# A change to a kernel

A Trainium2 kernel in Tile. Each change is traced through the code before it is run; then its result is given, and at the end why.

## The inputs

The reference program's inputs, by name, type and shape:

~~~text
x: float32 [1250, 1024]
src: int32 [20000]
dst: int32 [20000]
L0_gnn_ln_in_g: float32 [1024]
L0_gnn_ln_in_b: float32 [1024]
L0_gnn_W1: float32 [1024, 512]
L0_gnn_b1: float32 [512]
L0_gnn_W2: float32 [512, 256]
L0_gnn_b2: float32 [256]
L0_gnn_layer_Wa: float32 [3, 256, 256]
L0_gnn_layer_ba: float32 [3, 256]
L0_gnn_layer_Wb: float32 [3, 256, 256]
L0_gnn_layer_bb: float32 [3, 256]
L0_gnn_layer_ng: float32 [3, 256]
L0_gnn_layer_nb: float32 [3, 256]
L0_gnn_Wd1: float32 [256, 512]
L0_gnn_bd1: float32 [512]
L0_gnn_Wd2: float32 [512, 1024]
L0_gnn_bd2: float32 [1024]
L0_gnn_out_g: float32 [1024]
L0_gnn_out_b: float32 [1024]
L1_gnn_W_self0: float32 [1024, 1024]
L1_gnn_W_neigh0: float32 [1024, 1024]
L1_gnn_b0: float32 [1024]
L1_gnn_W_self1: float32 [1024, 1024]
L1_gnn_W_neigh1: float32 [1024, 1024]
L1_gnn_b1: float32 [1024]
~~~

## The kernel

This version passes the check below. Parts that the changes do not touch are left out, as marked.

~~~python
from contextlib import ExitStack
import numpy as np
import concourse.bass as bass
import concourse.tile as tile
from concourse import mybir
from concourse.masks import make_identity
from concourse._compat import with_exitstack
F32 = mybir.dt.float32
F32R = mybir.dt.float32r
BF16 = mybir.dt.bfloat16
F16 = mybir.dt.float16
I32 = mybir.dt.int32
AF = mybir.ActivationFunctionType
ALU = mybir.AluOpType
AX = mybir.AxisListType
PSUM = bass.MemoryType.PSUM
DRAM = bass.MemoryType.DRAM
P = 128
N = 1250
NG = 4
NN = N + NG
NT = 10
D = 1024
DH = 512
DB = 256
E = 20000
ET = (E + P - 1) // P
CAP = 4095
GT = 5
NGR = (ET + GT - 1) // GT
WIN = [(0, 16), (5, 21), (11, 31), (19, 39), (25, 51)]
GW, GWL = 50, 21
WMAX = 26
AW = NN + 16
CH = [(0, 418), (418, 418), (836, 418)]
NH = 5
NP = NT * P
HD = D // 2
CL = [(0, 384), (384, 512), (896, 358)]
CL_T = [(0, 3), (3, 7), (7, 10)]
PCH = [(0, 1), (2, 3), (4, 5), (6, 7), (8, 9)]
PW = 256
EPS = 1e-5
C_G, C_B, C_B1, C_BA, C_BD1 = 0, 8, 16, 20, 26
NVEC = 30
def gz(t):
    return P if t < NT - 1 else N - (NT - 1) * P + NG
def rz(t):
    return P if t < NT - 1 else N - (NT - 1) * P
@with_exitstack
def tile_gnn(ctx, tc, x, es, vecs, W1, W2, b2, Wa, Wb, bb, ng, nb, Wd1, Wd2, bd2, og, ob,
             Ws0, Wn0, b0l, Ws1, Wn1, b1l, out):
    nc = tc.nc
    V, S, G, T = nc.vector, nc.scalar, nc.gpsimd, nc.tensor
    dram = ctx.enter_context(tc.tile_pool(name="dram", bufs=1, space=DRAM))
    const = ctx.enter_context(tc.tile_pool(name="const", bufs=1))
    small = ctx.enter_context(tc.tile_pool(name="small", bufs=5))
    ring = ctx.enter_context(tc.tile_pool(name="ring", bufs=3))
    psp = tc.alloc_tile_pool(name="ps", bufs=4, space=PSUM, reuse_waits="tile")
    A_d = dram.tile([P, NT, NN], F32, name="A_d")
    A_g = dram.tile([P, NT, NN], F32, name="A_g")
    xg_d = dram.tile([NG, D], F32, name="xg_d")
    x1_d = dram.tile([NT, P, D], F32, name="x1_d")
    h1_d = dram.tile([NT, P, D], F32, name="h1_d")
    def bcast(ap, n):
        return bass.AP(tensor=ap.tensor, offset=ap.offset, ap=[[0, P], [1, n]])
    vec = const.tile([P, NVEC], F32, name="vec")
    ident = const.tile([P, P], F32, name="ident")
    epsc = const.tile([P, 1], F32, name="epsc")
    ones = const.tile([P, P], F32, name="ones")
    onesr = const.tile([2, P], F32R, name="onesr")
    def stats_to_rstd(mv, n):
        sd = small.tile([P, 1], F32, name="sd")
        S.activation(sd[:n], mv[:n, 1:2], AF.Sqrt, bias=epsc[:n])
        rs = small.tile([P, 1], F32, name="rs")
        V.reciprocal(rs[:n], sd[:n])
        return rs
    def bnstats(src, n, width):
        k = (width + 511) // 512
        st = small.tile([P, 2, 6], F32, name="st")
        for i in range(k):
            V.bn_stats(st[:n, i, :], src[:n, i * 512:min(width, i * 512 + 512)])
        mv = small.tile([P, 2], F32, name="mv")
        V.bn_aggr(mv[:n], st[:n, :k, :])
        return mv
    def mm3(ps, a_hi, a_lo, b_hi, b_lo, start, stop):
        T.matmul(ps, a_hi, b_hi, start=start, stop=False)
        T.matmul(ps, a_hi, b_lo, start=False, stop=False)
        T.matmul(ps, a_lo, b_hi, start=False, stop=stop)
    def pst(name, tag="ps", dt=F32):
        return psp.tile([P, 512], dt, name=name, tag=tag)
    def wraw():
        return ring.tile([P, 512], F32, name="wraw")
    def split_w(raw, hi, lo, eng=V):
        S.activation(hi, raw, AF.Copy)
        return eng.tensor_sub(lo, raw, hi.bitcast(F32))
    def inv_std(vs, n):
        sd = small.tile([P, 1], F32, name="sd")
        S.activation(sd[:n], vs[:n, 0:1], AF.Sqrt, bias=epsc[:n], scale=1.0 / D)
        rs = small.tile([P, 1], F32, name="rs")
        V.reciprocal(rs[:n], sd[:n])
        return rs
    def row_stats(src, n, s1, junk):
        nm = small.tile([P, 1], F32, name="nmm")
        V.tensor_scalar(nm[:n], s1[:n], -1.0 / D, None, ALU.mult)
        vs = small.tile([P, 1], F32, name="vs")
        S.activation(junk[:n], src[:n], AF.Square, bias=nm[:n], accum_out=vs[:n])
        return nm, inv_std(vs, n)
    def normalize(t_, n, nm, rs):
        nb_ = small.tile([P, 1], F32, name="nb_")
        V.tensor_mul(nb_[:n], nm[:n], rs[:n])
        S.activation(t_[:n], t_[:n], AF.Identity, bias=nb_[:n], scale=rs[:n])
    def relu_split(ps, w, bias, hi, lo, pool, width, act, eng=V):
        y = pool.tile([P, width], F32, name="ysp", tag="ysp", bufs=2)
        S.activation(y[:, :w], ps[:, :w], AF.Relu, bias=bias)
        if act:
            S.activation(hi, y[:, :w], AF.Copy)
        else:
            V.tensor_copy(hi, y[:, :w])
        eng.tensor_sub(lo, y[:, :w], hi.bitcast(F32))
    def load_x_rows(dst, t):
        n = rz(t)
        nc.sync.dma_start(dst[:n], x[t * P:t * P + n])
        if n < P:
            nc.sync.dma_start(dst[n:n + NG], xg_d)
    Ap = tc.alloc_tile_pool(name="A1", bufs=1, reuse_waits="tile")
    S1 = tc.alloc_tile_pool(name="S1", bufs=1, reuse_waits="tile")
    epsc0 = S1.tile([P, 1], F32, name="epsc0")
    est = S1.tile([P, 2 * NGR * GT + 3 * (NGR + 1) + 3 * GT], I32, name="est")
# ... lines 130 to 138 left out
    def fetch_x(t):
        xs[t] = S1.tile([P, D], F32, name=f"xs{t}", tag="xs", bufs=4)
        load_x_rows(xs[t], t)
# ... lines 142 to 144 left out
    zr = S1.tile([NP - NN, 64], F32, name="zr")
    G.memset(zr, 0.0)
    for dst in (xg_d, x1_d[NT - 1, gz(NT - 1):], h1_d[NT - 1, gz(NT - 1):]):
        k = dst.shape[0]
        nc.sync.dma_start(dst.rearrange("g (k c) -> g k c", c=64), zr[:k].unsqueeze(1).broadcast_to([k, D // 64, 64]))
# ... lines 150 to 153 left out
    def bn(t):
        st = small.tile([P, 2, 6], F32, name="st")
        for i in range(2):
            V.bn_stats(st[:, i], xs[t][:, i * 512:i * 512 + 512])
        return st
    def bn_mv(st, t):
        mv = small.tile([P, 2], F32, name="mv")
        V.bn_aggr(mv, st)
        return mv
    def bn_std(mv):
        sd = small.tile([P, 1], F32, name="sd")
        S.activation(sd, mv[:, 1:2], AF.Sqrt, bias=epsc)
        return mv, sd
    def bn_norm(t, mv, sd, cols=((0, D),)):
        rs = small.tile([P, 1], F32, name="rs")
        V.reciprocal(rs, sd)
        for lo, hi in cols:
            V.tensor_scalar(xs[t][:, lo:hi], xs[t][:, lo:hi], mv[:, 0:1], rs, ALU.subtract, ALU.mult)
            yield
    def warm_up(n):
        pw = pst("pw")
        for _ in range(n):
            T.matmul(pw[:, :256], iq[:, :P], iq[:, :256], start=True, stop=True)
    WA, WB = 0, 8
    order = {mybir.EngineType.DVE, mybir.EngineType.Activation, mybir.EngineType.Pool, mybir.EngineType.PE}
    with tc.high_priority(), tc.manual_schedule(engines=order):
        V.memset(epsc, EPS)
        S.activation(epsc0, epsc, AF.Sqrt)
        V.memset(ones, 1.0)
        iq = S1.tile([P, NT * WMAX], F16, name="iq")
        G.iota(iq, pattern=[[1, NT * WMAX]], base=1, channel_multiplier=0, allow_small_or_imprecise_dtypes=True)
        ir = S1.tile([P, P], BF16, name="ir")
        G.iota(ir, pattern=[[1, P]], base=0, channel_multiplier=0, allow_small_or_imprecise_dtypes=True)
        make_identity(nc, ident)
        dd, dn, blk = (S1.tile([P, NGR, GT], I32, name=nm_) for nm_ in ("dd", "dn", "blk"))
        va, vn = (S1.tile([P, NGR, GT], F32, name=nm_) for nm_ in ("va", "vn"))
        rp = S1.tile([P, NGR * GT, 2], BF16, name="rp")
        qp = S1.tile([P, NGR * GT, 2], F16, name="qp")
        q4 = S1.tile([P, NGR], F32, name="q4")
        vcnt = S1.tile([P, 1], F32, name="vcnt")
        anci = S1.tile([1, NGR + 1], I32, name="anci")
        ac, ad = (S1.tile([1, NGR + 1], F32, name=nm_) for nm_ in ("ac", "ad"))
        acnt = S1.tile([1, 2], F32, name="acnt")
# ... lines 197 to 206 left out
        V.scalar_tensor_tensor(va, vn, 1.0, va, ALU.mult, ALU.mult, accum_out=vcnt)
# ... lines 208 to 213 left out
        flf = S1.tile([1, 1], F32, name="flf")
        V.tensor_scalar(flf, pc[:1, 0:1], E + 2 * NGR + 0.5, None, ALU.is_lt)
        fli = S1.tile([1, 1], I32, name="fli")
        V.tensor_copy(fli, flf)
        warm_up(WB)
    def pairs(ap):
        return ap.unsqueeze(len(ap.shape)).broadcast_to(list(ap.shape) + [2])
# ... lines 221 to 233 left out
    cb = S1.tile([P, NGR], F32, name="cb")
    carry = {}
    def ln_x(t):
# ... lines 237 to 244 left out
        junk = S1.tile([P, D], BF16, name="junk", tag="junk", bufs=1)
        s1 = small.tile([P, 1], F32, name="s1")
# ... lines 247 to 249 left out
    pa = {}
    onehot = {}
    LOOK = 1
    def one_hots(g):
        k = min(GT, ET - g * GT)
        R = S1.tile([P, GT, P], BF16, name="R", tag="R", bufs=LOOK + 2)
# ... lines 256 to 258 left out
        Q = []
        for j in range(0, k, 2):
            n = min(2, k - j)
            m = NT * (WIN[j][1] - WIN[j][0])
            q = S1.tile([P, n, m], BF16, name=f"Q{j}", tag=f"Q{j}", bufs=LOOK + 2)
# ... lines 264 to 272 left out
    def edge_tile(e):
        g, j = divmod(e, GT)
        R, Q = onehot[g]
# ... lines 276 to 285 left out
        if g < NGR - 1:
            carry[g] = S1.tile([P, NT, 1], F32, name="carry", tag="carry", bufs=4)
# ... lines 288 to 292 left out
    def ahead(g):
        nonlocal n_oh
        while n_oh < min(NGR, g):
            one_hots(n_oh)
            n_oh += 1
    def some_edges(k):
        nonlocal n_ed
        for _ in range(k):
            ahead(n_ed // GT + LOOK + 1)
            if n_ed < ET:
                edge_tile(n_ed)
                n_ed += 1
    flag = nc.values_load(fli[0:1, 0:1], min_val=0, max_val=1)
    bases = []
    for g0, g1, top in ((1, NGR - 1, AW - GW), (NGR - 1, NGR, AW - GWL)):
        on = [nc.values_load_multi_w_load_instructions(
            anci[0:1, g0:g1], engines=[eng], min_val=0, max_val=top,
            skip_runtime_bounds_check_because="the bases are node numbers, limited above before the load")[1]
            for eng in (mybir.EngineType.Activation, mybir.EngineType.Pool)]
        bases += zip(*on)
    with tc.If(flag > 0):
        acc = Ap.tile([P, NT, AW], F32, name="acc", tag="A")
        V.memset(acc, 0.0)
        general_adjacency(tc, psp, acc[:, :, :N], (esrc, est[:, ne:2 * ne]), ident, ones, x, A_g, xg_d)
        A = Ap.tile([P, NT, AW], F32R, name="A", tag="A")
        nc.sync.dma_start(A.bitcast(F32)[:, :, :NN], A_g)
    hpool = tc.alloc_tile_pool(name="H", bufs=1, side="right", reuse_waits="tile")
    hf = [hpool.tile([P, 5, DB], F32, name=f"hf{i}") for i in range(2)]
    def new_h(i):
        return [[hpool.tile([P, 5, DB], F32R, name=f"h{i}{s}{j}", tag=f"h{s}{j}", bufs=2) for j in range(2)]
                for s in "hl"]
    B1 = tc.alloc_tile_pool(name="B1", bufs=1, side="right", reuse_waits="tile")
    W1h = B1.tile([P, 8, DH], F32R, name="w1h")
    W1l = B1.tile([P, 8, DH], F32R, name="w1l")
    b1c = const.tile([P, 4], F32, name="b1c")
    def fetch_W1(k):
        if k not in raws:
            if k < 7:
                raws[k] = B1.tile([P, DH], F32, name=f"w1r{k}", tag="yh" if k % 2 else "yl", bufs=2)
            else:
                raws[k] = wraw()
            nc.sync.dma_start(raws[k], W1[k * P:(k + 1) * P])
    def split_W1(k):
        raw = raws[k]
        split_w(raw, W1h[:, k], W1l[:, k], G)
    h0 = {}
    def new_h0(c):
        return [B1.tile([P, 8, PW + 2], F32R, name=f"h0{s}{c}", tag=f"h0{s}", bufs=2) for s in "hl"]
    def transpose_x(c, ks=(0, 2, 4, 6)):
        tiles = PCH[c]
        w = sum(gz(t) for t in tiles)
        if c not in h0:
            h0[c] = new_h0(c)
# ... lines 346 to 358 left out
    b2c = S1.tile([P, DB], F32, name="b2c")
    W2h, W2l = (hpool.tile([P, 4, DB], F32R, name=f"w2{s}", tag=f"h{s}0", bufs=2) for s in "hl")
    def load_W2():
        for i in range(2):
            raw = wraw().rearrange("p (k f) -> p k f", k=2)
            nc.sync.dma_start(raw, W2[i * 256:(i + 1) * 256].rearrange("(k p) f -> p k f", p=P))
            split_w(raw, W2h[:, 2 * i:2 * i + 2], W2l[:, 2 * i:2 * i + 2], G)
    yt = {}
    def y_chunk(c, f, per):
        w = sum(gz(t) for t in PCH[c])
        if f % 2 == 0:
            yt[c, f // 2] = (B1.tile([P, 2, PW], F32R, name="yh", tag="yh", bufs=2),
                             B1.tile([P, 2, PW], F32R, name="yl", tag="yl", bufs=2))
# ... lines 372 to 374 left out
        else:
            ps = pst("ps_y")
            fs = slice(f * P, f * P + P)
            for k in range(8):
                mm3(ps[:, :w], W1h[:, k, fs], W1l[:, k, fs], h0[c][0][:, k, :w], h0[c][1][:, k, :w],
                    k == 0, k == 7)
                some_edges((k + 1) * per // 8 - k * per // 8)
        relu_split(ps, w, b1c[:, f:f + 1], yh[:, f % 2, :w], yl[:, f % 2, :w], S1, PW, f % 2 == 0, V)
    hh, hl = new_h("i")
    def h_rows(t):
        n = gz(t)
        o = (t % 2) * P
        ps = pst("ps_h")
        for k in range(4):
            yh, yl = yt[t // 2, k // 2]
            mm3(ps[:n, :DB], yh[:, k % 2, o:o + n], yl[:, k % 2, o:o + n], W2h[:, k], W2l[:, k], k == 0, k == 3)
        i, j = t // 5, t % 5
        V.tensor_add(hf[i][:n, j], ps[:n, :DB], b2c[:n])
        S.activation(hh[i][:n, j], hf[i][:n, j], AF.Copy)
        G.tensor_sub(hl[i][:n, j], hf[i][:n, j], hh[i][:n, j].bitcast(F32))
    for k in range(3, 7):
        fetch_W1(k)
# ... lines 397 to 400 left out
    HEAD = 256
    with tc.manual_schedule(engines=order):
        std0 = bn_std(bn_mv(st0, 0))
        split_W1(0)
        std1 = bn_std(bn_mv(bn(1), 1))
        parts = [bn_norm(t, *std, ((0, HEAD), (HEAD, D))) for t, std in enumerate((std0, std1))]
        for part in 2 * parts:
            next(part)
        mv2 = bn_mv(bn(2), 2)
# ... lines 410 to 425 left out
        for k in range(8):
            for f in range(4):
                fs = slice(f * P, f * P + P)
                mm3(first[f][:, :PW + 2], W1h[:, k, fs], W1l[:, k, fs], h0[0][0][:, k], h0[0][1][:, k],
                    k == 0, k == 7)
            if k == 0:
# ... lines 432 to 452 left out
    NC = len(PCH)
    SLOTS = 13
# ... lines 455 to 476 left out
    WD2 = tc.alloc_tile_pool(name="WD2", bufs=1, reuse_waits="tile")
    asum = WD2.tile([P, NN], F32, name="asum", tag="wd2_3")
    C3 = tc.alloc_tile_pool(name="C3", bufs=1, reuse_waits="tile")
    bd2c, obc = (C3.tile([P, D], F32, name=nm_) for nm_ in ("bd2c", "obc"))
    B2 = tc.alloc_tile_pool(name="B2", bufs=1, side="right", reuse_waits="tile")
    identr = B2.tile([P, P], F32R, name="identr")
    V.tensor_copy(identr, ident)
    dg_d = dram.tile([P, NN], F32, name="dg_d")
    def degrees():
        for c0, w in CL:
            ps = pst("ps_d")
            T.matmul(ps[:, :w], ones, asum[:, c0:c0 + w], start=True, stop=True)
            V.tensor_scalar(asum[:, c0:c0 + w], ps[:, :w], -1.0, 1.0, ALU.add, ALU.max)
            nc.sync.dma_start(dg_d[:, c0:c0 + w], asum[:, c0:c0 + w])
    L = {}
    loads = {}
    def load_wab(i, eng=G):
        wh, wl = (B2.tile([P, 4, DB], F32R, name=f"wab{s}{i}", tag=f"w{i % 2}{s}") for s in "hl")
        for j, src in enumerate((Wa, Wb)):
            raw = wraw().rearrange("p (k f) -> p k f", k=2)
            nc.sync.dma_start(raw, src[i].rearrange("(k p) f -> p k f", p=P))
            split = split_w(raw, wh[:, 2 * j:2 * j + 2], wl[:, 2 * j:2 * j + 2], eng)
            loads["wab"] = split
        L[i] = dict(ps={}, w=(wh, wl))
    def begin_layer(i):
        ngc, nbc = (B2.tile([P, DB], F32, name=nm_, tag=nm_, bufs=1) for nm_ in ("ngc", "nbc"))
        bbr = wraw()[0:1, :DB]
        bbl = wraw()[0:1, :DB]
        bbc = B2.tile([2, DB], F32R, name="bbc", bufs=1)
        nc.sync.dma_start(bbr, bass.AP(tensor=bb.tensor, offset=bb.offset + i * DB, ap=[[DB, 1], [1, DB]]))
        split_w(bbr, bbc[0:1], bbl)
        nc.sync.dma_start(bbc[1:2].bitcast(F32), bbl)
        nc.sync.dma_start(ngc, bcast(ng[i], DB))
        loads["nb"] = nc.sync.dma_start(nbc, bcast(nb[i], DB))
        z = new_z(("zh", "zl")) + new_z(("z1h", "z1l")) if i else z_first + new_z(("z1h", "z1l"))
        L[i].update(vecs=(bbc, ngc, nbc), z=z)
    def new_z(names):
        return [[B2.tile([P, NN], F32R, name=f"{nm_}{k}", tag=f"{nm_}{k}") for k in range(2)] for nm_ in names]
    def agg(i, c, t0, t1, fs=(0, 1)):
        c0, w = CL[c]
        for f in fs:
            if t0 == 0:
                L[i]["ps"][c, f] = pst("ps_z", "pa")
            ps = L[i]["ps"][c, f]
            for t in range(t0, t1):
                n = gz(t)
                for s, hx in enumerate((hh, hl)):
                    T.matmul(ps[:, :w], hx[t // 5][:n, t % 5, f * P:(f + 1) * P], A[:n, t, c0:c0 + w],
                             start=(t == 0 and s == 0), stop=(t == NT - 1 and s == 1))
            if t1 == NT:
                zh, zl = L[i]["z"][:2]
                cs = slice(c0, c0 + w)
                S.activation(zh[f][:, cs], ps[:, :w], AF.Copy)
                V.tensor_sub(zl[f][:, cs], ps[:, :w], zh[f][:, cs].bitcast(F32))
    def z1_chunk(i, c):
        c0, w = CL[c]
        cs = slice(c0, c0 + w)
        zh, zl, z1h, z1l = L[i]["z"]
        wh, wl = L[i]["w"]
        for f in range(2):
            ps = pst("ps_z1")
            for k in range(2):
                mm3(ps[:, :w], wh[:, k, f * P:(f + 1) * P], wl[:, k, f * P:(f + 1) * P],
                    zh[k][:, cs], zl[k][:, cs], k == 0, k == 1)
            bias = vec[:, C_BA + 2 * i + f:C_BA + 2 * i + f + 1]
            relu_split(ps, w, bias, z1h[f][:, cs], z1l[f][:, cs], B2, 512, f == 0)
    def z2_rows(i, t, nh, nl):
# ... lines 544 to 552 left out
        z2 = B2.tile([P, DB], F32, name="z2", tag="z2", bufs=2)
# ... lines 554 to 563 left out
    def load_Wd1():
        wd1h, wd1l = (B2.tile([P, 2, DH], F32R, name=f"wd1{s}", tag=f"w1{s}") for s in "hl")
        wd1.extend((wd1h, wd1l))
        for k in range(2):
            raw = wraw()
            nc.sync.dma_start(raw, Wd1[k * P:(k + 1) * P])
            split_w(raw, wd1h[:, k], wd1l[:, k], G)
    def load_Wd2(k):
        both = WD2.tile([P, 2, D], F32R, name=f"wd2_{k}", tag=f"wd2_{k}")
        hi, lo = wd2[k] = both[:, 0], both[:, 1]
        for i in range(2):
            raw = wraw()
            fs = slice(i * 512, i * 512 + 512)
            nc.sync.dma_start(raw, Wd2[k * P:(k + 1) * P, fs])
            split_w(raw, hi[:, fs], lo[:, fs], G)
    z_first = new_z(("zh", "zl"))
    load_wab(1)
# ... lines 581 to 588 left out
    for i in range(3):
        nh, nl = new_h(i)
        def rows(*ts):
            for t in ts:
                z2_rows(i, t, nh, nl)
        z1_chunk(i, 0)
        z1_chunk(i, 1)
        rows(0, 1)
        agg(i, 2, 0, 5, (0,))
        rows(2, 3)
        agg(i, 2, 5, NT, (0,))
        if i == 1:
            degrees()
            load_Wd2(2)
        rows(4)
        agg(i, 2, 0, NT, (1,))
        rows(5, 6)
        if i == 2:
            break
        z1_chunk(i, 2)
        hh, hl = nh, nl
        agg(i + 1, 0, 0, 4)
        rows(7, 8, 9)
        begin_layer(i + 1)
        agg(i + 1, 1, 0, 4)
# ... lines 614 to 630 left out
    AD = Ap.tile([P, NT, AW], F32R, name="AD", tag="A")
# ... lines 632 to 634 left out
    hT_all = [[B2.tile([P, NN], F32R, name=f"hT{s}{f}", tag=f"{nm_}{f}") for f in range(2)]
              for s, nm_ in enumerate(("zh", "zl"))]
    def hidden_in(c):
        tiles = PCH[c]
        w = sum(gz(t) for t in tiles)
        if c:
            c0 = tiles[0] * P
            hT[c] = [[hT_all[s][f][:, c0:c0 + w] for f in range(2)] for s in range(2)]
        else:
            hT[c] = [[B2.tile([P, PW], F32R, name=f"hT{s}{f}") for f in range(2)] for s in range(2)]
# ... lines 645 to 652 left out
    def hidden(c):
        w = sum(gz(t) for t in PCH[c])
        th, tl = hT[c]
        for f in range(4):
            dh, dl = d1[c, f // 2]
            ps = pst("ps_d1")
            for k in range(2):
                mm3(ps[:, :w], wd1[0][:, k, f * P:(f + 1) * P], wd1[1][:, k, f * P:(f + 1) * P],
                    th[k][:, :w], tl[k][:, :w], k == 0, k == 1)
            relu_split(ps, w, vec[:, C_BD1 + f:C_BD1 + f + 1], dh[:, f % 2, :w], dl[:, f % 2, :w], B2, 512,
                       f % 2 == 0)
    urow, vrow, stat = {}, {}, {}
    def decode_mm(t, between=None):
# ... lines 666 to 668 left out
        for i in range(2):
            fs = slice(i * 512, i * 512 + 512)
            ps = pst("ps_dd")
            for k in range(4):
                dh, dl = d1[t // 2, k // 2]
                mm3(ps[:n], dh[:, k % 2, o:o + n], dl[:, k % 2, o:o + n], wd2[k][0][:, fs], wd2[k][1][:, fs],
                    k == 0, k == 3)
            res.append(ps)
            if between is not None and i == 0:
                transpose_x1(between)
        return res
    def decode_sum(t, res):
        n = gz(t)
        ut = urow[t]
        acc = small.tile([P, 2], F32, name="acc2")
        for i, ps in enumerate(res):
            fs = slice(i * 512, i * 512 + 512)
            V.scalar_tensor_tensor(ut[:n, fs], ps[:n], 1.0, ut[:n, fs], ALU.mult, ALU.add,
                                   accum_out=acc[:n, i:i + 1])
        s1 = small.tile([P, 1], F32, name="s1")
        V.tensor_add(s1[:n], acc[:n, 0:1], acc[:n, 1:2])
        stat[t] = row_stats(ut, n, s1, junk3)
    def decode_norms(t):
        n = gz(t)
        ut, vt = urow.pop(t), vrow[t]
        nm, rs = stat.pop(t)
        V.scalar_tensor_tensor(ut[:n], ut[:n], nm[:n], ogc[:n], ALU.add, ALU.mult)
        s2 = small.tile([P, 1], F32, name="s2")
        V.scalar_tensor_tensor(vt[:n], ut[:n], rs[:n], vt[:n], ALU.mult, ALU.add, accum_out=s2[:n])
        nm, rs = row_stats(vt, n, s2, ut)
        normalize(vt, n, nm, rs)
        nc.scalar.dma_start(x1_d[t, :n], vt[:n])
    for t in range(2):
        vrow[t] = hpool.tile([P, D], F32, name=f"vt{t}", tag=f"hl{t}", bufs=2)
        load_x_rows(vrow[t], t)
        urow[t] = hpool.tile([P, D], F32, name=f"ut{t}", tag=f"hh{t}", bufs=2)
        G.tensor_add(urow[t], vrow[t], bd2c)
        G.tensor_add(vrow[t], vrow[t], obc)
    def norm_consts(pool, *tags):
        ogc = pool.tile([P, D], F32, name="ogc", tag=tags[0])
        nc.sync.dma_start(ogc, bcast(og, D))
        return ogc, pool.tile([P, D], BF16, name="junk3", tag=tags[1])
    hidden_in(0)
    z1_chunk(2, 2)
    hidden(0)
    rows(7)
    hidden_in(1)
    rows(8)
    rows(9)
    ogc, junk3 = norm_consts(B2, "w0h", "w0l")
    res = decode_mm(0)
# ... lines 720 to 733 left out
    X1 = tc.alloc_tile_pool(name="X1", bufs=1, side="right", reuse_waits="tile")
    XT = X1.tile([P, 8, NP], F32, name="XT", tag="x")
    G.memset(XT[:, :, NN:], 0.0)
    WP = tc.alloc_tile_pool(name="WP", bufs=4, side="right", reuse_waits="tile")
    TQ = tc.alloc_tile_pool(name="TQ", bufs=4, side="right", reuse_waits="tile")
    QR = tc.alloc_tile_pool(name="QR", bufs=2, side="right", reuse_waits="tile")
    S3 = tc.alloc_tile_pool(name="S3", bufs=1, side="right", reuse_waits="tile")
    def decode_load(t):
        n = gz(t)
        vt = vrow[t] = S3.tile([P, D], F32, name="vt", tag="vt", bufs=4)
        if t < 2:
            nc.sync.dma_start(vt, x1_d[t])
            return
        load_x_rows(vt, t)
        ut = urow[t] = S3.tile([P, D], F32, name="ut", tag="ut", bufs=3)
        G.tensor_add(ut[:n], vt[:n], bd2c[:n])
        G.tensor_add(vt[:n], vt[:n], obc[:n])
    def transpose_x1(t):
        n = gz(t)
        vt = vrow.pop(t)
        for g in range(2):
            pt = pst("pt3", "pa").rearrange("p (k c) -> p k c", c=P)
            for k in range(4):
                kk = 4 * g + k
                T.transpose(pt[:, k, :n], vt[:n, kk * P:(kk + 1) * P], ident[:n, :n])
            S.activation(XT[:, 4 * g:4 * g + 4, t * P:t * P + n], pt[:, :, :n], AF.Copy)
    LAYER = [(Ws0, Wn0), (Ws1, Wn1)]
    COLS = {1: ((0, 0), (1, 1), 1), 2: ((0, 0), None, 0), 3: ((0, 1), (1, 1), -1), 4: ((1, 0), (0, 0), -1),
            5: ((1, 1), None, 0), 6: ((0, 0), (0, 1), 1), 7: ((1, 0), (1, 1), 1)}
    ROWS = {1: ((0, 0), (1, 1), ALU.add), 2: ((0, 1), (1, 1), ALU.add), 3: ((0, 0), None, None),
            4: ((1, 1), None, None), 5: ((0, 0), (1, 0), ALU.add), 6: ((0, 1), (0, 0), ALU.subtract),
            7: ((1, 0), (1, 1), ALU.subtract)}
    HN = NH * P
    stage = wraw
    def w_cols(i, M, k, slot, eng=G):
        a, b, sign = COLS[M]
        raw = stage()
        nc.sync.dma_start(raw, LAYER[i][a[0]][k * P:(k + 1) * P, a[1] * HD:(a[1] + 1) * HD])
        if b is not None:
            other = stage()
            nc.sync.dma_start(other, LAYER[i][b[0]][k * P:(k + 1) * P, b[1] * HD:(b[1] + 1) * HD])
            eng.tensor_tensor(raw, raw, other, ALU.add if sign > 0 else ALU.subtract)
        split_w(raw, slot[:, 0], slot[:, 1])
        return slot
    def w_slot():
        return WP.tile([P, 2, HD], F32R, name="w", tag="w")
    def t_rows(M, at):
        def part(which, half):
            return (MT if which else XT)[:, :, half * HN:(half + 1) * HN][at]
        a, b, op = ROWS[M]
        src = part(*a)
        shape = list(src.shape)
        if b is not None:
            other, src = src, QR.tile(shape, F32, name="traw", tag="raw")
            G.tensor_tensor(src, other, part(*b), op)
        if len(shape) == 2:
            both = TQ.tile([P, 2, HN], F32R, name="th", tag="t")
            hi, lo = both[:, 0], both[:, 1]
        else:
            hi, lo = (TQ.tile(shape, F32R, name=f"t{nm_}", tag="t") for nm_ in "hl")
        S.activation(hi, src, AF.Copy)
        V.tensor_sub(lo, src, hi.bitcast(F32))
        return hi, lo
    class Ahead:
        def __init__(self, make, todo):
            self.make, self.todo, self.made, self.n = make, todo, {}, 0
        def upto(self, n):
            while self.n < min(n, len(self.todo)):
                self.made[self.n] = self.make(*self.todo[self.n])
                self.n += 1
        def pop(self, n):
            return self.made.pop(n)
    def t_k(M, k):
        return t_rows(M, (slice(None), k))
    w3 = {}
    for t in (2, 3):
        decode_load(t)
    ogc, junk3 = norm_consts(S3, "ogc", "junk3")
    for t in (0, 1):
        decode_load(t)
    t3 = Ahead(t_k, [(3, k) for k in range(8)])
    for t in range(2, NT + 1):
        if t < NT:
            res = decode_mm(t, t - 3 if t >= 4 else None)
        if t == 2:
            transpose_x1(0)
        if t >= 3:
            decode_norms(t - 1)
        if t < NT:
            decode_sum(t, res)
            if t + 2 < NT:
                decode_load(t + 2)
        if t in (6, 7, 8, 9):
            w3[t - 6] = w_cols(0, 3, t - 6, w_slot(), V)
        if t in (7, 8, 9):
            t3.upto(t - 6)
    C3.release()
    WD2.release()
    Ap.release()
    Ap = tc.alloc_tile_pool(name="A2", bufs=1, reuse_waits="tile")
    R4 = tc.alloc_tile_pool(name="R4", bufs=1, reuse_waits="tile")
    psp.release()
    ps4 = tc.alloc_tile_pool(name="ps4", bufs=7, space=PSUM, reuse_waits="tile")
    def pst(name, tag="p"):
        return ps4.tile([P, 512], F32, name=name, tag=tag, bufs=7 if tag == "p" else 1)
    n_stage = 0
    def stage():
        nonlocal n_stage
        n_stage += 1
        return R4.tile([P, HD], F32, name="stage", bufs=6) if n_stage % 3 else wraw()
    def bias_rows(b):
        bc = R4.tile([P, D], F32, name="bc")
        nc.sync.dma_start(bc, bcast(b, D))
        return bc
    bc = bias_rows(b0l)
    dgb = R4.tile([P, NN], F32, name="dgb")
    nc.sync.dma_start(dgb, dg_d)
    NA = 8
    def new_A():
        return (Ap.tile([P, NA, AW], F32R, name="Aa", tag="Aa"), Ap.tile([P, NT - NA, AW], F32R, name="Ab", tag="Ab"))
    def A_of(t):
        return A[0][:, t] if t < NA else A[1][:, t - NA]
    def load_A(t):
        n = gz(t)
        nc.sync.dma_start(A_of(t).bitcast(F32)[:, :NN], A_d[:, t])
        V.tensor_sub(A_of(t)[:n, t * P:t * P + n], A_of(t)[:n, t * P:t * P + n].bitcast(F32), ident[:n, :n])
    def c_half(pool, name, tag):
        return pool.tile([P, NH, HD], F32, name=name, tag=tag, bufs=1)
    def nodes(half, t):
        return gz(t + NH * half)
    in_order = tc.manual_schedule(engines={mybir.EngineType.PE})
    in_order.__enter__()
    def mm_k(pss, tl, k, w):
        for t, ps in enumerate(pss):
            n = slice(t * P, (t + 1) * P)
            mm3(ps, tl[0][:, n], tl[1][:, n], w[:, 0], w[:, 1], k == 0, k == 7)
    c12 = c_half(R4, "c12", "c12")
    pss = [pst("ps_m") for _ in range(NH)]
    A = new_A()
    for k in range(8):
        mm_k(pss, t3.pop(k), k, w3[k])
        for t in range(NT * k // 8, NT * (k + 1) // 8):
            load_A(t)
        if k < 4:
            w3[k + 4] = w_cols(0, 3, k + 4, w_slot())
        t3.upto(k + 5)
    for t in range(NH):
        V.tensor_add(c12[:, t], pss[t], bc[:, HD:])
    for c0, w in CH:
        V.reciprocal(dgb[:, c0:c0 + w], dgb[:, c0:c0 + w])
    def load_q(rows, f, parts=((0, NT),)):
        raw = QR.tile([P, NT, P], F32, name="qraw", tag="raw")
        q = [TQ.tile([P, NT, P], F32R, name=f"q{nm_}", tag="t") for nm_ in "hl"]
        for t0, t1 in parts:
            nc.sync.dma_start(raw[:, t0:t1], rows[t0:t1, :, f * P:(f + 1) * P].rearrange("t p f -> p t f"))
        for t0, t1 in parts:
            S.activation(q[0][:, t0:t1], raw[:, t0:t1], AF.Copy)
            V.tensor_sub(q[1][:, t0:t1], raw[:, t0:t1], q[0][:, t0:t1].bitcast(F32))
        return q
    def mean_T(qs, fs, by_tile=(), between=None):
        pss = [[pst("ps_A") for _ in CH] for _ in fs]
        parts = [[(j, c, t) for j in range(len(fs)) for c in range(len(CH)) for t in range(t0, t1)]
                 for t0, t1 in by_tile or ((0, NT),)]
        for part in parts:
            if by_tile:
                part.sort(key=lambda jct: (jct[0], jct[2], jct[1]))
            for j, c, t in part:
                n, (c0, w) = gz(t), CH[c]
                if by_tile and c == 0:
                    between(j, t)
                for s in range(2):
                    T.matmul(pss[j][c][:, :w], qs[j][s][:n, t], A_of(t)[:n, c0:c0 + w], start=(t == 0 and s == 0),
                             stop=(t == NT - 1 and s == 1))
        for j, f in enumerate(fs):
            for c, (c0, w) in enumerate(CH):
                V.tensor_mul(MT[:, f, c0:c0 + w], pss[j][c][:, :w], dgb[:, c0:c0 + w])
    def h1_row(c, half, t, cols):
        n, tt = nodes(half, t), t + NH * half
        S.activation(c[:n], c[:n], AF.Relu)
        nc.scalar.dma_start(h1_d[tt, :n, cols * HD:(cols + 1) * HD], c[:n])
    def h1_T(c, half, t, cols):
        n, tt = nodes(half, t), t + NH * half
        pt = pst("pt3", "pa").rearrange("p (k c) -> p k c", c=P)
        for k in range(4):
            T.transpose(pt[:, k, :n], c[:n, k * P:(k + 1) * P], ident[:n, :n])
        S.activation(XT[:, 4 * cols:4 * cols + 4, tt * P:tt * P + n], pt[:, :, :n], AF.Copy)
    stats = {}
    def out_stats(c, half, t, cols):
        n, tt = rz(t + NH * half), t + NH * half
        if tt not in stats:
            stats[tt] = small.tile([P, 2, 6], F32, name="st6", bufs=NT + 1)
        V.bn_stats(stats[tt][:n, cols], c[:n])
    def out_row(cs, half, t):
        n, tt = rz(t + NH * half), t + NH * half
        mv = small.tile([P, 2], F32, name="mv")
        V.bn_aggr(mv[:n], stats.pop(tt)[:n])
        sd = small.tile([P, 1], F32, name="sd")
        S.activation(sd[:n], mv[:n, 1:2], AF.Sqrt, bias=epsc[:n])
        rs = small.tile([P, 1], F32, name="rs")
        V.reciprocal(rs[:n], sd[:n])
        for j, c in enumerate(cs):
            V.tensor_scalar(c[:n], c[:n], mv[:n, 0:1], rs[:n], ALU.subtract, ALU.mult)
            nc.sync.dma_start(out[tt * P:tt * P + n, j * HD:(j + 1) * HD], c[:n])
    def residual(c, half, cols):
        for t in range(NH):
            n = nodes(half, t)
            nc.sync.dma_start(c[:n, t], x1_d[t + NH * half, :n, cols * HD:(cols + 1) * HD])
    def add_bias(blk, t):
        half, cols = WHERE[blk]
        n = nodes(half, t)
        G.tensor_add(C[blk][:n, t], C[blk][:n, t], bc[:n, cols * HD:(cols + 1) * HD])
    ADDS = {3: ((12, 1), (22, 1)), 6: ((22, 1),), 2: ((21, 1), (22, -1)), 1: ((22, 1), (11, 1)),
            4: ((21, 1), (11, 1)), 5: ((12, 1), (11, -1)), 7: ((11, 1),)}
    BIAS = {3: (22,), 2: (11, 21), 4: (12,)}
    WHERE = {11: (0, 0), 12: (0, 1), 21: (1, 0), 22: (1, 1)}
    done = []
    def transposes(most=1):
        for _ in range(min(most, len(done))):
            c, half, cols, t = done.pop(0)
            h1_T(c[:, t], half, t, cols)
    R5 = MT = None
    X1_AT = {(0, 4): 7, (1, 0): 8, (1, 4): 9}
    PARTS = ((0, NH), (NH, NA), (NA, NT))
    q2 = [load_q(x1_d, f, PARTS) for f in range(2)]
    for i in range(2):
        last = i == 1
        order = [3, 6, 2, 1, 4, 5, 7] if last else [6, 2, 1, 4, 5, 7]
        ends = {}
        for M in order:
            for blk, _ in ADDS[M]:
                ends[blk] = M
        rows = h1_d if last else x1_d
        by_k = order[:-1] if last else order
        steps = [(M, k) for M in by_k for k in range(8)]
        W = Ahead(lambda M, k: w_cols(i, M, k, w_slot()), steps)
        tk = Ahead(t_k, steps)
        fs = (4, 5, 6, 7, 0, 1, 2, 3) if last else range(8)
        def between(j, t):
            nonlocal R5, MT
            if not last:
                if (j, t) in X1_AT:
                    transpose_x1(X1_AT[j, t])
                if (j, t) == (1, NA):
                    S3.release()
                    R5 = tc.alloc_tile_pool(name="R5", bufs=1, side="right", reuse_waits="tile")
                    MT = R5.tile([P, 8, NP], F32, name="MT")
                    G.memset(MT[:, :, NN:], 0.0)
                return
            if j == 0:
                return
            transposes()
            if t == NH - 1:
                for tt in range(NA, NT):
                    load_A(tt)
        q = [load_q(rows, fs[2])]
        mean_T(q2, fs[:2], ((0, NA), (NA, NT)), between)
        for j in range(2, 8):
            if j < 7:
                q.append(load_q(rows, fs[j + 1]))
            else:
                tk.upto(2)
            mean_T(q[:1], fs[j:j + 1])
            q.pop(0)
            if j >= 4:
                W.upto(j - 3)
        if last:
            c12 = c_half(R4, "c12", "c12")
        cb = Ap.tile([P, 2 * NH, HD], F32, name="cb", tag="Aa")
        C = {12: c12, 22: cb[:, :NH], 21: cb[:, NH:], 11: c_half(Ap, "c11", "Ab")}
        if last:
            residual(C[12], 0, 1)
            residual(C[22], 1, 1)
        fresh = set() if last else {21, 11, 22}
        def add_to(M, t, ps):
            for blk, sign in ADDS[M]:
                half, cols = WHERE[blk]
                n = nodes(half, t)
                c = C[blk][:n, t]
                src = c if blk not in fresh else c12[:n, t] if blk == 22 else bc[:n, cols * HD:(cols + 1) * HD]
                if sign > 0:
                    V.tensor_add(c, ps[:n], src)
                else:
                    V.tensor_sub(c, src, ps[:n])
                if ends[blk] != M:
                    continue
                if not last:
                    h1_row(C[blk][:, t], half, t, cols)
                    done.append((C[blk], half, cols, t))
                    continue
                later.append((blk, t))
        later = []
        def finish(most=1):
            for _ in range(min(most, len(later))):
                blk, t = later.pop(0)
                half, cols = WHERE[blk]
                out_stats(C[blk][:, t], half, t, cols)
                if blk in (21, 11):
                    out_row((C[blk][:, t], C[blk + 1][:, t]), half, t)
        for s, (M, k) in enumerate(steps):
            if k == 0:
                pss = [pst("ps_m") for _ in range(NH)]
            mm_k(pss, tk.pop(s), k, W.pop(s))
            if k == 7:
                for t in range(NH):
                    if t == 2:
                        W.upto(s + 5)
                        tk.upto(s + 5)
                    add_to(M, t, pss[t])
                fresh -= {blk for blk, _ in ADDS[M]}
            elif last:
                finish()
            else:
                transposes()
                if M == 5 and k == 6:
                    A = new_A()
            W.upto(s + 5)
            tk.upto(s + 5)
            if last:
                for blk, t in [(blk, t) for blk in BIAS.get(M, ()) for t in range(NH)][k::8]:
                    add_bias(blk, t)
            if last:
                if (M, k) == (3, 4):
                    residual(C[21], 1, 0)
                if (M, k) == (6, 4):
                    residual(C[11], 0, 0)
                if (M, k) == (5, 3):
                    W7 = X1.tile([P, 8, 2, HD], F32R, name="W7", tag="x")
                if M == 5 and 3 <= k < 7:
                    for kk in (2 * k - 6, 2 * k - 5):
                        w_cols(i, order[-1], kk, W7[:, kk], (V, G)[kk % 2])
            elif M == 7:
                load_A(k)
                if k == 1:
                    bc = bias_rows(b1l)
                if k in (5, 6):
                    q2 = [load_q(h1_d, 4 + j, PARTS) for j in range(k - 4)] if k == 5 else q2 + [load_q(h1_d, 5, PARTS)]
    tl = t_rows(7, (slice(None), slice(None), slice(0, P)))
    for t in range(NH):
        nxt = t_rows(7, (slice(None), slice(None), slice((t + 1) * P, (t + 2) * P))) if t < NH - 1 else None
        ps = pst("ps_m")
        for k in range(8):
            mm3(ps, tl[0][:, k], tl[1][:, k], W7[:, k, 0], W7[:, k, 1], k == 0, k == 7)
        tl = nxt
        add_to(7, t, ps)
        later.sort(key=lambda bt: (bt[1], -bt[0]))
        finish(2)
    in_order.__exit__(None, None, None)
    R5.release()
    R4.release()
    ps4.release()
    QR.release()
    TQ.release()
    WP.release()
    X1.release()
    Ap.release()
def general_adjacency(tc, psp, acc, edges, ident, ones, x, A_g, xg_d):
    nc = tc.nc
    V, S, G, T = nc.vector, nc.scalar, nc.gpsimd, nc.tensor
    RD = 250
    with tc.tile_pool(name="gen", bufs=1, side="right") as g:
        ir = g.tile([P, P], F32, name="g_ir")
        G.iota(ir, pattern=[[1, P]], base=0, channel_multiplier=0, allow_small_or_imprecise_dtypes=True)
        iq = g.tile([P, NT * RD], F32, name="g_iq", tag="g_iq")
        G.iota(iq, pattern=[[1, NT * RD]], base=0, channel_multiplier=0, allow_small_or_imprecise_dtypes=True)
        ne = edges[0].shape[1]
        bi = g.tile([P, ne], I32, name="g_bi")
        ef = g.tile([P, 3, ne], F32, name="g_ef")
        V.tensor_scalar(bi, edges[0], 7, None, ALU.logical_shift_right)
        V.tensor_copy(ef[:, 1], bi)
        V.scalar_tensor_tensor(ef[:, 0], bi, float(-P), edges[0], ALU.mult, ALU.add)
        V.tensor_copy(ef[:, 2], edges[1])
        q2 = g.tile([P, 5, ne], F32, name="g_q2")
        v2 = g.tile([P, ne], F32, name="g_v2")
        for j in range(5):
            q = q2[:, j]
            V.tensor_scalar(q, ef[:, 2], float(-RD * j), None, ALU.add)
            V.tensor_scalar(v2, q, 0.0, None, ALU.is_ge)
            V.scalar_tensor_tensor(v2, q, float(RD), v2, ALU.is_lt, ALU.mult)
            V.scalar_tensor_tensor(q, ef[:, 1], float(RD), q, ALU.mult, ALU.add)
            V.scalar_tensor_tensor(q, q, 1.0, v2, ALU.add, ALU.mult)
            V.tensor_scalar(q, q, -1.0, None, ALU.add)
        R = g.tile([P, P], BF16, name="g_R")
        Q = g.tile([P, NT, RD], BF16, name="g_Q", tag="g_Q")
        with tc.For_i(0, ET, 1) as i:
            V.tensor_scalar(R, ir, ef[:, 0, bass.ds(i, 1)], None, ALU.is_equal)
            for j in range(5):
                V.tensor_scalar(Q.rearrange("p b d -> p (b d)"), iq, q2[:, j, bass.ds(i, 1)], None, ALU.is_equal)
                for m in range(5):
                    ps = psp.tile([P, 2, RD], F32, name="g_ps", tag="ps")
                    T.matmul(ps, R, Q[:, 2 * m:2 * m + 2], start=True, stop=True)
                    a = acc[:, 2 * m:2 * m + 2, j * RD:(j + 1) * RD]
                    V.tensor_add(a, ps, a)
        mx = g.tile([P, NT], F32, name="g_mx")
        V.tensor_reduce(mx, acc, AX.X, ALU.max)
        act = g.tile([P, NG, NT], F32, name="g_act")
        for j in range(NG):
            V.tensor_scalar(act[:, j], mx, float(CAP * (j + 1)) + 0.5, None, ALU.is_gt)
        actf = act.rearrange("p j b -> p (j b)")
        row = g.tile([P, 1], F32, name="g_row")
        V.tensor_reduce(row, actf, AX.X, ALU.add)
        tri = g.tile([P, P], F32, name="g_tri")
        prow = g.tile([P, P], F32, name="g_prow")
        G.iota(prow, pattern=[[1, P]], base=0, channel_multiplier=-1, allow_small_or_imprecise_dtypes=True)
        V.tensor_scalar(tri, prow, 0.0, None, ALU.is_gt)
        ps = psp.tile([P, 512], F32, name="g_pr", tag="ps")
        T.matmul(ps[:, 0:1], tri, row, start=True, stop=True)
        slot = g.tile([P, NG * NT + 1], F32, name="g_slot")
# ... lines 1141 to 1143 left out
        sel = g.tile([P, NG, NT, NG], F32, name="g_sel")
        sel2 = g.tile([P, NT, NG], F32, name="g_sel2")
# ... lines 1146 to 1152 left out
        gp = [psp.tile([P, 512], F32, name=f"g_gp{c}", tag="ps") for c in range(3)]
        cj = g.tile([P, N], F32, name="g_cj", tag="g_row")
# ... lines 1155 to 1162 left out
        gr = g.tile([NG, NN], F32, name="g_gr")
# ... lines 1164 to 1166 left out
        gc = g.tile([P, NT, NG], F32, name="g_gc")
        oh = g.tile([P, NT * P], F32, name="g_oh", tag="g_Q")
        rep = g.tile([P, P], F32, name="g_rep")
        junk = g.tile([P, N], F32, name="g_junk", tag="g_row")
        for b in range(NT):
            V.tensor_scalar(acc[:, b], acc[:, b], float(CAP), None, ALU.min)
        for s in range(NG):
            for b in range(NT):
                V.tensor_scalar(rep, ones, sel2[:, b, s:s + 1], None, ALU.mult)
                ps = psp.tile([P, 512], F32, name="g_po", tag="ps")
# ... lines 1177 to 1187 left out
        ar = g.tile([P, NN], F32R, name="g_ar", tag="g_row")
# ... lines 1189 to 1192 left out
        grr = g.tile([NG, NN], F32R, name="g_grr")
# ... lines 1194 to 1196 left out
        px = [psp.tile([P, 512], F32, name=f"g_px{c}", tag="ps") for c in range(2)]
        xt = g.tile([P, D], F32, name="g_xt", tag="g_iq")
# ... lines 1199 to 1204 left out
        xg = g.tile([NG, D], F32, name="g_xg")
# ... lines 1206 to 1208 left out
_PRE = "L0_gnn_"
_OUTS = [((1250, 1024), "float32")]
def kernel(**inputs):
    import concourse.bacc as _bacc
    import concourse.tile as _tile
    from concourse import mybir as _mybir
    from concourse.bass_utils import run_bass_kernel_spmd as _run
    a = {k: np.ascontiguousarray(v) for k, v in inputs.items()}
    def edges(v, fill):
        full = np.full(NGR * GT * P, fill, dtype=v.dtype)
        full[:E] = v
        return full.reshape(NGR * GT, P).T
    def cols(v):
        return v.reshape(-1, P).T
# ... lines 1223 to 1232 left out
    for k in ("W1", "W2", "b2", "layer_Wa", "layer_Wb", "layer_bb", "layer_ng", "layer_nb", "Wd1", "Wd2",
              "bd2", "out_g", "out_b"):
        named.append((k, a[_PRE + k]))
    for k in ("W_self0", "W_neigh0", "b0", "W_self1", "W_neigh1", "b1"):
        named.append(("l1_" + k, a["L1_gnn_" + k]))
    nc = _bacc.Bacc("TRN2", target_bir_lowering=False, num_devices=1, dynamic_dma_scratch_size=2048)
    arrays, args = {}, []
    for name, v in named:
        arrays[f"in_{name}_dram"] = v
        args.append(nc.dram_tensor(f"in_{name}_dram", v.shape, _mybir.dt.from_np(v.dtype),
                                   kind="ExternalInput").ap())
    for i, (shape, dtype) in enumerate(_OUTS):
        dt = _mybir.dt.from_np(np.dtype(dtype))
        args.append(nc.dram_tensor(f"out_{i}_dram", shape, dt, kind="ExternalOutput").ap())
# ... lines 1247 to 1251 left out
~~~

## The check

Each version is built for the chip and then run in the instruction-level simulator with its race detector on. The run must end, and the outputs must be finite and agree with the reference within bounds. A version can fail by a data race, a semaphore race, a deadlock, NaN or inf, wrong values, a read of memory that it has not written, or a refusal by the build. The simulator fills memory that was never written with NaN and refuses most reads of bytes that still belong to an earlier tile. Tile gives a tile its slot at its first write; tiles of one tag take their slots in the order in which the code first writes them, while other ready work may be reordered; a deadlock over slots is found when the kernel is built.

## Change 1, to the kernel above

~~~diff
--- before.py
+++ after.py
@@ -861,7 +861,7 @@
         return pool.tile([P, NH, HD], F32, name=name, tag=tag, bufs=1)
     def nodes(half, t):
         return gz(t + NH * half)
-    in_order = tc.manual_schedule(engines={mybir.EngineType.PE})
+    in_order = tc.manual_schedule(engines=order | {mybir.EngineType.SP})
     in_order.__enter__()
     def mm_k(pss, tl, k, w):
         for t, ps in enumerate(pss):
~~~

### Trace

1. The diff has one hunk. `tc.manual_schedule(engines={mybir.EngineType.PE})` becomes `engines=order | {mybir.EngineType.SP}`. No buffer, shape, tag, bank or index changes. What changes is which engines keep code order between `in_order.__enter__()` and `in_order.__exit__(None, None, None)`. That region covers both final layers and therefore the tags "t", "raw", "w", "p", "pa", "stage", "Aa" and "Ab".

2. Is `order` still a set at that line? Its last assignment above is `order = {mybir.EngineType.DVE, mybir.EngineType.Activation, mybir.EngineType.Pool, mybir.EngineType.PE}`. The list `order = [3, 6, 2, 1, 4, 5, 7] if last else ...` is assigned later, inside `for i in range(2)`. The union is therefore legal, and it names all five engines. SP is the sync engine that issues `nc.sync.dma_start`.

3. With every engine in code order, each slot wait must be satisfied without any instruction that stands behind the waiter on its engine. First stretch, the `for k in range(8)` loop. Before it `t3.upto(t - 6)` at t=9 has made 3 tiles, and w3 holds 4. Trip k=0: `mm_k` reads t3[0] and w3[0]; then `w_cols(0, 3, 4, ...)` takes the slot of w3[0], and `t3.upto(5)` makes 3 and 4. Live "t" tiles are 1 to 4, four of four. Trip k=3: w3[7] takes the slot of w3[3], and t3 reaches 7. Trip k=7 pops the last one. Every freed slot has its readers earlier in the code, so this stretch runs.

4. `q2 = [load_q(x1_d, f, PARTS) for f in range(2)]`. Each `load_q` makes two TQ tiles of tag "t", so q2 holds 4, with TQ `bufs=4`. The two "raw" tiles fill QR's 2 slots. The slots come from t3 tiles whose matmuls are all coded earlier. This closes.

5. i=0: `q = [load_q(rows, fs[2])]` stands before `mean_T(q2, fs[:2], ((0, NA), (NA, NT)), between)`. The raw DMA waits for the first q2 raw, whose readers are the earlier `S.activation(q[0]...)` and `V.tensor_sub`; that is satisfied. Next comes `S.activation(q[0][:, t0:t1], raw[:, t0:t1], AF.Copy)`, the first write of a fifth "t" tile. All four slots belong to q2, and q2's only later readers are the matmuls of `mean_T`, coded afterwards. ACT therefore stands at this instruction until the q2[0] matmuls end, at t=9 in the second part.

6. Can PE reach those matmuls with ACT standing there? The first part has j=0, t=0 to 7, three chunks each. They read q2 and `A_of(t)`, loaded and corrected by `load_A` in the loop of step 3, and take 6 "p" banks of 7; the 5 `ps_m` tiles are evacuated by V adds to c12 coded earlier. So t=0 to 3 run.

7. At j=0, t=4, c=0, `between(0, 4)` finds `X1_AT = {(0, 4): 7, ...}` and calls `transpose_x1(7)`. For g=0, `pst("pt3", "pa")` uses the new `pst`, where `bufs=7 if tag == "p" else 1` gives "pa" one slot. Four transposes fill it, and `S.activation(XT[:, 4 * g:4 * g + 4, ...], pt[:, :, :n], AF.Copy)` must empty it. For g=1 the next `T.transpose` writes a new "pa" tile and needs that one slot.

8. Does anything let that ACT copy run? It is coded after the ACT copy of step 5. With PE alone in order it could be moved ahead. With Activation in the set it stays behind. The chain is: the PE transpose for g=1 waits for the ACT copy of pt g=0; that stands behind the ACT write of the fifth "t" tile; that waits for release of q2[0]'s high tile; that waits for j=0 matmuls at t=4 to 9, which stand behind the g=1 transpose on PE. The cycle is closed, independently of timing.

9. Could another engine or slot free it? "t" has exactly four slots, all held by q2, and each is read at t=8 and 9 in the second part. The "pa" reader is ACT only. Neither SP nor Pool takes part, so the cycle needs only PE and Activation in the set.

10. The i=1 pass has a similar shape: `q = [load_q(rows, fs[2])]` precedes `mean_T(q2...)`, whose `between` calls `transposes()`, with ACT copies out of "pa". It would meet the same wait, but the i=0 cycle comes first. The order within an engine adds no unordered access, so no race is gained.

11. Weighing: the name, the set union and the first loop hold. The slot cycle of step 8 is certain on every schedule that keeps code order on PE and ACT, and a deadlock over slots is found at build. Forecast: a deadlock at the first `mean_T` of layer 0.

Verdict before the run: it deadlocks (chance of passing: 4 in 100).

### Result

The version deadlocked.

~~~text
DeadlockException: Deadlock detected!
Tile qh_5512 (needed by I-5515, InstActivation from kernel.py::890) is waiting for a slot of tag 't' of pool 'TQ' (bufs=4); all of that tag's slots are held by qh_5488, qh_5500, ql_5489, ql_5501.
Tile qraw_5763 (needed by I-5766, InstDMACopy from kernel.py::888) is waiting for a slot of tag 'raw' of pool 'QR' (bufs=2); all of that tag's slots are held by qraw_5511, qraw_5691.
Tile pt3_5553 (needed by I-5554, InstMatmult from kernel.py::758) is waiting for a slot of tag 'pa' of pool 'ps4' (bufs=1); all of that tag's slots are held by pt3_5547.
If the tiles on a line above must be live at the same time, raise bufs= for their tag or give some of them another tag.
  line 1247, in kernel: with _tile.TileContext(nc) as tc:
~~~

## Trying a fix

Steps 5 to 8 found this fault: I-5515 of line 890 is step 5's fifth write, qh_5512 against qh_5488, ql_5489, qh_5500 and ql_5501 of q2; pt3_5553 at I-5554 of line 758 is step 8's second transpose behind pt3_5547. qraw_5763 merely queues behind qraw_5511, which the stopped copy reads. Coding that load after its slots' last matmuls suffices.

~~~diff
--- before.py
+++ after.py
@@ -986,6 +986,6 @@
                 for tt in range(NA, NT):
                     load_A(tt)
+        mean_T(q2, fs[:2], ((0, NA), (NA, NT)), between)
         q = [load_q(rows, fs[2])]
-        mean_T(q2, fs[:2], ((0, NA), (NA, NT)), between)
         for j in range(2, 8):
             if j < 7:
~~~

In both passes the transposes' ACT copies now precede the load, and its slots are freed by earlier matmuls. One write still precedes its slot's release: at M=7, k=6 the second q2 low tile waits for t tile 47. PE reads that at k=7 with no vector work between, so no cycle forms. Every other tag counted fits in code order. A semaphore race from the new order on five engines remains the main risk. Chance of passing: 83 in 100.

The patched version passed the check.

The run confirms that the load after `mean_T` passes with all five engines in code order; it was not run on a chip. The patch cures the fault for the check. It gives up coding the split of the third column block ahead of `mean_T`'s `V.tensor_mul` lines. "No vector work between" is wrong: the rest of `load_q`'s subtractions stand there, but `mm_k` needs none of them. That spot needs no mending.

## Why change 1 failed

With PE and Activation in code order, a write that waits for a slot holds back everything coded behind it on its engine. If, for every slot of the tag, the slot's last reader, or an instruction coded before it on its own ordered engine, needs any of that, the wait cannot end. The wait stands at the split because a tile gets its slot at its first write. Before the change only PE kept code order, so the copies out of "pa" could go ahead of the waiting split.

On a chip. The build stops while the instructions are being ordered, so no program exists and nothing reaches a chip.

The trace in hindsight. Steps 5, 7 and 8 decided it. Step 6 is false in one count: the j=0 matmuls "take 6 "p" banks of 7", but j=0 writes three; the other three are first written at j=1. Seven slots cover either number.

Step 9's claim that SP and Pool take no part fits the run: the patched version passes with both still ordered. A build with PE and Activation alone ordered is not run. Step 10's second-layer cycle is not shown by the message; the patched version avoids it by the same moved line, which stands in the loop over both layers. No step that mattered rested on left-out lines.

To carry over. When more engines are put into code order, find for each first write of a full tag the last reader of the slot it needs. Then check that neither that reader nor, where its engine is also in code order, any instruction coded before it there waits, directly or through other instructions, for something coded after the write on the writing engine.
